# A change to a kernel

A Trainium2 kernel in raw Bass. Each change is traced through the code before it is run; then its result is given, and at the end why.

## The inputs

The reference program's inputs, by name, type and shape:

~~~text
L0_attn_x: float32 [8, 512, 256]
L0_attn_w_qkv: float32 [256, 768]
L0_attn_b_qkv: float32 [768]
L0_attn_w_out: float32 [256, 256]
L0_attn_b_out: float32 [256]
L0_ffn_wqkv: float32 [2, 256, 1536]
L0_ffn_q_scale: float32 [2, 64]
L0_ffn_k_scale: float32 [2, 64]
L0_ffn_wo: float32 [2, 512, 256]
L0_ffn_ln_g: float32 [2, 256]
L0_ffn_ln_b: float32 [2, 256]
L0_ffn_w1: float32 [2, 256, 1364]
L0_ffn_b1: float32 [2, 1364]
L0_ffn_w2: float32 [2, 682, 256]
L0_ffn_b2: float32 [2, 256]
~~~

## The kernel

This version passes the check below. Parts that the changes do not touch are left out, as marked.

~~~python
from contextlib import ExitStack
from dataclasses import dataclass
import numpy as np
import concourse.bass as bass
from concourse import mybir
F32 = mybir.dt.float32
F32R = mybir.dt.float32r
BF16 = mybir.dt.bfloat16
ALU = mybir.AluOpType
ACT = mybir.ActivationFunctionType
AX = mybir.AxisListType
P = 128
NEG = -1.0e30
MADE = 15
LN_EPS = 1e-5
NB, S, DM = 8, 512, 256
TB = S // P
KT = DM // P
AH, AD = 16, 16
HP = 4
AG = AH // HP
FH, FD = 8, 64
INNER = FH * FD
HID = 682
DEPTH = 2
def wait_apart(eng, K, sem, value):
    if not isinstance(value, int):
        value = eng.snap(eng.to_reg(value))
        eng.wait_ge(K["made"], MADE)
    eng.wait_ge(sem, value)
def constants(nc, ctx):
    sb = lambda name, shape, dt: ctx.enter_context(nc.sbuf_tensor(name, shape, dt))
    return {
# ... lines 34 to 39 left out
        "made": ctx.enter_context(nc.semaphore("const_made")),
    }
def make_constants(pool, k):
    made = k["made"]
    pool.memset(k["ident"][:, :], 0.0).then_inc(made, 1)
    pool.wait_ge(made, 1)
    pool.affine_select(out=k["ident"][:, :], in_=k["ident"][:, :], compare_op=ALU.not_equal, fill=1.0, base=0,
                       pattern=[[-1, P]], channel_multiplier=1).then_inc(made, 1)
    pool.memset(k["identb"][:, :], 0.0).then_inc(made, 1)
    pool.memset(k["window"][:, :, :], 0.0).then_inc(made, 1)
    pool.memset(k["window_sw"][:, :, :], 0.0).then_inc(made, 1)
    pool.wait_ge(made, 5)
    pool.affine_select(out=k["identb"][:, :], in_=k["identb"][:, :], compare_op=ALU.not_equal, fill=1.0, base=0,
                       pattern=[[-1, P]], channel_multiplier=1).then_inc(made, 1)
    for m, n, sign in ((k["window"], 1, -1), (k["window"], 0, 1)):
        pool.affine_select(out=m[:, n, :], in_=m[:, n, :], compare_op=ALU.is_ge, fill=NEG, base=0,
                           pattern=[[sign, P]], channel_multiplier=-sign).then_inc(made, 1)
    for at in (0, P // 2):
        pool.wait_ge(made, 8 + 4 * at // P)
        m = k["window_sw"][at:at + P // 2]
        pool.affine_select(out=m[:, 0, :], in_=m[:, 0, :], compare_op=ALU.is_ge, fill=NEG, base=at - P // 2,
                           pattern=[[1, P]], channel_multiplier=-1).then_inc(made, 1)
        pool.affine_select(out=m[:, 1, :], in_=m[:, 1, :], compare_op=ALU.is_ge, fill=NEG, base=P // 2 - at,
                           pattern=[[-1, P]], channel_multiplier=1).then_inc(made, 1)
    pool.wait_ge(made, 12)
    pool.memset(k["half"][:, :], -0.5).then_inc(made, 1)
    pool.memset(k["least"][:, 0:1], -1e-24).then_inc(made, 1)
    pool.memset(k["least"][:, 1:2], 1e-24).then_inc(made, 1)
    pool.wait_ge(made, MADE)
class Stage:
    def __init__(self, steps, ahead, opening, base, **engines):
        self.steps, self.ahead, self.opening, self.base, self.engines = steps, ahead, opening, base, engines
# ... lines 72 to 107 left out
PLACES = [
    dict(w=0, work=32768, xt=69632, Q=77888, K=98368, V=114752, rots=122944, xr=127040, negm=131136, mrow=135232,
         PT=140352, PS=156736, rr=162880, pick=166976, zt=172096, zh=180288, zl=188480, wo=196672),
    dict(w=131136, work=163968, xt=155712, Q=100416, K=0, V=16384, rots=200832, xr=94976, negm=40960, mrow=45056,
         PT=50688, PS=67072, rr=73216, pick=93696, zt=77312, zh=85504, zl=32768, wo=122944)]
class ZeroRows:
    def __init__(self, nc, ctx, rows):
        self.rows, self.tile = rows, ctx.enter_context(nc.sbuf_tensor("zero_row", [NB, DM // 4], F32))
        self.made, self.out = ctx.enter_context(nc.semaphore("zero_set")), ctx.enter_context(nc.semaphore("zero_out"))
    def set(self, dve):
        dve.memset(self.tile[:, :], 0.0).then_inc(self.made, 1)
    def store(self, sp):
        sp.wait_ge(self.made, 1)
# ... lines 121 to 125 left out
def first_attention(nc, ctx, K, at, banks, scr, w, xin, rows_out, zeros, ahead, x, w_qkv, b_qkv, w_out, b_out, dst):
    sb = lambda name, shape, dt=F32: ctx.enter_context(nc.sbuf_tensor("a_" + name, shape, dt))
    put = lambda offset, name, shape, dt=F32: at(offset, "a_" + name, shape, dt)
    sem = lambda name: ctx.enter_context(nc.semaphore("a_" + name))
# ... lines 130 to 134 left out
    part_f = put(65536, "part_f", [P, 2, S])
    qk_hi, qk_lo = put(49152, "qk_hi", [P, 4, S], F32R), put(57344, "qk_lo", [P, 4, S], F32R)
    ODD, SHIFT = 64, 63
    Q, Kk = put(77888, "Q", [P, AH // 2, S + P], F32R), put(98368, "K", [P, AH // 2, S], F32R)
    tri = put(205888, "tri", [P, 2, P], BF16)
    V = put(114752, "V", [P, TB, AH, 32])
    negm = sb("negm", [P, TB, AH])
# ... lines 142 to 148 stand in the diff
    NC = S // 32
    ot, on = put(196672, "ot", [P, NC, 32]), put(198720, "on", [P, NC, 32], F32R)
    zn, rc = put(200768, "zn", [P, NC, AD]), sb("rc", [P, NC])
    ztf = put(201792, "ztf", [P, S])
    zt = put(172096, "zt", [P, AG, S], F32R)
    xr = put(188480, "xr", [P, TB, DM])
    y, out = put(192576, "y", [P, TB, DM]), rows_out
    st, mv = sb("st", [P, TB, 6]), sb("mv", [P, TB, 2])
    ve, rs, nb, half = sb("ve", [P, TB]), sb("rs", [P, TB]), sb("nb", [P, TB]), K["half"]
    FB = banks.single[0:2]
# ... lines 159 to 163 left out
    MX = banks.double
    SC = banks.single[2:4]
# ... lines 166 to 168 left out
    x_in, front_full, front_free = sem("x_in"), sem("front_full"), sem("front_free")
    lo_done, v_done, xhi_done, xlo_done = sem("lo_done"), sem("v_done"), sem("xhi_done"), sem("xlo_done")
    parts_out = [sem(f"parts_out{n}") for n in range(2)]
# ... lines 172 to 181 left out
    out_done, stored = sem("out_done"), ahead.ready
    NF, NE = 10, 4
# ... lines 184 to 186 left out
    STEPS = parse("""
# ... lines 188 to 195 left out
    FIRST = [s for s in STEPS if s[0][0] == "f"]
    def sync(sp):
# ... lines 198 to 208 left out
        def do(name, i, b):
            if name == "f_x":
                if not isinstance(b, int):
                    sp.wait_ge(front_full, (b - 1) * NF + 2)
                    sp.dma_start(xin[:, :, :], x[b].rearrange("(t p) d -> p t d", p=P)).then_inc(x_in, 16)
            elif name == "f_qe":
                sp.wait_ge(front_free, b * NE + 1 + i)
                sp.dma_start(scr[b, 0, P * i:P * i + P], qk_hi[:, i, :].bitcast(F32)).then_inc(parts_out[i // 2], 16)
                sp.wait_ge(lo_done, b * 4 + 1 + i)
                sp.dma_start(scr[b, 1, P * i:P * i + P], qk_lo[:, i, :].bitcast(F32)).then_inc(parts_out[i // 2], 16)
            elif name == "f_load":
                wait_apart(sp, K, parts_out[i // 2], b * 64 + 64)
# ... lines 221 to 226 left out
                for t, dst_t, order in ((t0, Q, (0, 0, 1)), (t0 + 1, Kk, (0, 1, 0))):
                    for slot, part in enumerate(order):
# ... lines 229 to 232 left out
                                .then_inc(stacked[i], 16)
            elif name in ("mt", "f_mt"):
                sp.wait_ge(mrow_done, b * AG + i + 1)
                for hh in range(2):
                    at = ODD * hh + SHIFT
                    for p in range(PG):
# ... lines 239 to 247 stand in the diff
                sp.wait_ge(front_full, NB * NF)
                sp.wait_ge(stored, 16)
                ahead.first(sp)
            elif name == "nwo":
                sp.wait_ge(o_full, NB * AG)
                ahead.load_wo(sp)
            elif name == "end" and isinstance(b, int):
                sp.wait_ge(out_done, NB * TB)
                sp.dma_start(dst[NB - 1, 1:1 + S].rearrange("(t p) d -> p t d", p=P), out[:, :, :])\
                    .then_inc(ahead.last, 16)
                zeros.done(sp)
        return do
    def gpsimd(pool):
# ... lines 261 to 265 left out
        for n, at in enumerate((0, ODD)):
# ... lines 267 to 270 left out
        for n, at in enumerate((32, ODD + 32)):
            pool.memset(Kk[at:at + 32, :, :].bitcast(F32), 1.0).then_inc(stacks_set, 1)
            pool.wait_ge(stacks_set, n + 1)
        def do(name, i, b):
            if name == "xr":
                pool.wait_ge(y_done, b * TB)
                pool.dma_start(xr[:, :, :], x[b].rearrange("(t p) d -> p t d", p=P)).then_inc(xr_in, 16)
            elif name == "f_qe":
                pool.wait_ge(front_free, b * NE + 1 + i)
                pool.wait_ge(parts_out[i // 2], b * 64)
                pool.tensor_tensor(qk_lo[:, i, :], part_f[:, i % 2, :], qk_hi[:, i, :], ALU.subtract)\
                    .then_inc(lo_done, 1)
            elif name in ("ms", "f_ms"):
# ... lines 284 to 289 left out
            elif name == "z1" and i < AG - 1:
                wait_apart(pool, K, norm, b * 8 + 2 * i + 2)
                pool.tensor_copy(on[:, :, 0:AD], zn[:, :, :]).then_inc(zn_split, 1)
                pool.wait_ge(zn_split, b * 8 + 2 * i + 1)
                pool.tensor_tensor(on[:, :, AD:2 * AD], zn[:, :, :], on[:, :, 0:AD], ALU.subtract)\
# ... lines 295 to 303 left out
            elif name == "end" and not isinstance(b, int):
# ... lines 305 to 307 left out
        return do
    def scalar(act):
        nc.scalar.preload_act_table_set("natural_log_exp_and_others")
        def do(name, i, b):
            if name == "f_xe":
                for h in range(KT):
                    act.wait_ge(front_full, b * NF + h + 1)
# ... lines 315 to 320 stand in the diff
                    act.wait_ge(b_loaded, 64)
            elif name == "f_qe":
                act.wait_ge(front_full, b * NF + 3 + i)
                act.wait_ge(parts_out[i // 2], b * 64)
                nc.scalar.activation(qk_hi[:, i, :], QK_IN[i][:, :], ACT.Identity,
                                     bias=bqk[:, i:i + 1])
                act.wait_ge(lo_done, b * 4 + max(i - 1, 0))
# ... lines 328 to 332 left out
            elif name == "z3":
# ... lines 334 to 337 left out
            elif name == "end":
# ... lines 339 to 343 left out
            elif name in ("mt", "f_mt"):
# ... lines 345 to 347 left out
            elif name in ("st", "f_st"):
# ... lines 349 to 356 left out
            elif name == "ns":
                act.wait_ge(front_full, NB * NF)
                ahead.high(act, ahead_raw, i)
        return do
    def vector(dve):
# ... lines 362 to 366 left out
        def do(name, i, b):
# ... lines 368 to 389 left out
            elif name == "f_v":
                dve.wait_ge(b_loaded, 64)
                dve.wait_ge(v_set, 2)
                dve.wait_ge(front_full, b * NF + 7 + i)
# ... lines 394 to 408 left out
            elif name == "z1":
# ... lines 410 to 414 left out
                if i == AG - 1:
                    dve.wait_ge(norm, b * 8 + 2 * i + 2)
                    dve.tensor_copy(on[:, :, 0:AD], zn[:, :, :]).then_inc(zn_split, 1)
# ... lines 418 to 425 left out
            elif name == "out":
# ... lines 427 to 433 left out
                dve.bn_stats(st[:, i, :], y[:, i, :]).then_inc(stats, 1)
# ... lines 435 to 442 left out
    def tensor(pe):
# ... lines 444 to 450 left out
        def do(name, i, b):
            if name == "f_x":
                pe.wait_ge(x_in, b * 16 + 16)
                for h in range(KT):
# ... lines 455 to 459 left out
                    if isinstance(b, int):
                        pe.wait_ge(K["made"], 2)
# ... lines 462 to 464 left out
                    m.then_inc(front_full, 1)
            elif name == "f_qk":
# ... lines 467 to 481 left out
                m.then_inc(front_full, 1)
            elif name == "f_v":
# ... lines 484 to 500 left out
                m.then_inc(front_full, 1)
            elif name in ("sm", "f_sm"):
# ... lines 503 to 509 left out
                if i == 0:
                    pe.wait_ge(tri_set, 4)
                    pe.wait_ge(K["made"], MADE)
# ... lines 513 to 596 left out
                for g in range(AG):
                    pe.matmul(Y_IN[i][:, 0:DM], zt[:, g, tok], wo_hi[:, g, :],
                              start=(g == 0), stop=False)
                    m = pe.matmul(Y_IN[i][:, 0:DM], zt[:, g, tok], wo_lo[:, g, :],
                                  start=False, stop=(g == AG - 1))
                m.then_inc(y_full, 1)
        return do
# ... lines 604 to 610 stand in the diff
        self.nc, self.x, self.wqkv, self.wo_w, self.w = nc, x, wqkv, wo_w, w
        self.w_hi, self.w_lo = (t[:, :].rearrange("p (k n) -> p k n", k=KT) for t in w)
        self.wo_hi, self.wo_lo = (at(place["wo"] + 4096 * n, f"lw{lay}_wo{n}", [P, INNER // P, DM], F32R)
                                  for n in range(2))
        self.wo = at(place["rr"], f"lw{lay}_wo_raw", [P, INNER // P, DM], F32)
        self.xin = xin
        self.x_in, self.loaded, self.hi_done, self.lo_done = sem("x_in"), sem("loaded"), sem("hi_done"), sem("lo_done")
# ... lines 618 to 633 left out
    def low(self, dve, raw, n):
        dve.wait_ge(self.hi_done, n + 1)
        if n < KT:
            dve.tensor_tensor(self.w_lo[:, n, :], raw[n], self.w_hi[:, n, :], ALU.subtract).then_inc(self.lo_done, 1)
        else:
            dve.tensor_tensor(self.wo_lo[:, :, :], self.wo[:, :, :], self.wo_hi[:, :, :], ALU.subtract)\
                .then_inc(self.lo_done, 1)
def local_attention(nc, ctx, K, at, place, banks, sem, lay, before, own, ahead, rows_out, x, q_scale, k_scale, rot, dst):
    sb = lambda name, shape, dt=F32: ctx.enter_context(nc.sbuf_tensor(f"l{lay}_" + name, shape, dt))
    put = lambda spot, name, shape, dt=F32, off=0: at(place[spot] + off, f"l{lay}_" + name, shape, dt)
    w_hi, w_lo, wo_hi, wo_lo, xin, x_in = own.w_hi, own.w_lo, own.wo_hi, own.wo_lo, own.xin, own.x_in
# ... lines 645 to 656 left out
    pick = put("pick", "pick", [P, 2, P], F32R)
# ... lines 658 to 662 left out
    zt = put("zt", "zt", [P, INNER // P, S])
    zh, zl = put("zh", "zh", [P, INNER // P, S], F32R), put("zl", "zl", [P, INNER // P, S], F32R)
    xr, out = put("xr", "xr", [P, TB, DM]), rows_out
    FB = [banks.double[0][:, n, :] for n in range(2)]
    MX = [banks.double[1][:, n, :] for n in range(2)]
    SC = banks.single[0:2]
    OB, SB = banks.single[2:4]
    YB = [OB, SB]
    base, end = lay * NB, lay * NB + NB
# ... lines 672 to 674 left out
    front_full, hi_done = sem("front_full"), sem("hi_done")
# ... lines 676 to 685 left out
    xr_in, stored = sem("xr_in"), ahead.ready
    NF, QK_AT, T_AT, V_AT = 22, 2, 10, 18
    FREED = V_AT
    PAIRS, UNITS = FH // 2, FH // 2 * TB // 2
    STEPS = parse("""
        f_x:0 f_xe:0 st:0 sm:4 f_qk:0 f_qe:0 st:1 f_qk:1 ps:0 f_qe:1 f_iv:0 f_qk:2 sm:5 f_qe:2 st:2 f_qk:3
        f_qe:3 sm:6 pv:0 f_qk:4 f_iv:1 f_qe:4 f_qk:5 f_qe:5 sm:7 sv:0 z:0 st:3 f_qk:6 ps:1 f_iv:2 f_qe:6 zn:0
        mt:1 f_qk:7 f_qe:7 st:4 f_iv:3 pv:1 st:5 ps:2 sv:1 z:1 st:6 zn:1 f_t:0 f_te:0 zs:0 pv:2 sv:2 f_sm:0
        f_t:1 zs:1 z:2 f_te:1 st:7 zn:2 f_sm:1 f_t:2 pv:3 f_te:2 f_sm:2 ps:3 f_t:3 sv:3 f_te:3 f_sm:3 xr:0 zs:2
        z:3 f_v:0 zn:3 zs:3 f_v:1 f_v:2 f_mt:0 f_v:3 out:0""")
# ... lines 696 to 702 stand in the diff
                    sp.wait_ge(signal, count)
                for w in range(2):
                    for c in range(2):
                        sp.dma_start(rots[:, w, c, :, :], rot[w, c].rearrange("(t p) d -> p t d", p=P))\
                            .then_inc(rots_in, 16)
            elif name == "f_x":
                if not isinstance(b, int):
                    sp.wait_ge(front_full, (b - 1) * NF + 2)
                    sp.wait_ge(own.ready, 16 * NB - 16)
                    sp.wait_ge(own.last, 16)
                    sp.dma_start(xin[:, :, :], x[b - base].rearrange("(t p) d -> p t d", p=P)).then_inc(x_in, 16)
            elif name == "xr":
                sp.wait_ge(y_done, b * TB)
                sp.wait_ge(own.ready, 16 * NB - 16)
                sp.wait_ge(own.last, 16)
                sp.dma_start(xr[:, :, :], x[b - base].rearrange("(t p) d -> p t d", p=P)).then_inc(xr_in, 16)
            elif name == "nw":
# ... lines 720 to 725 stand in the diff
                sp.wait_ge(y_done, end * TB)
                sp.dma_start(dst[NB - 1, 1:1 + S].rearrange("(t p) d -> p t d", p=P), out[:, :, :])\
                    .then_inc(ahead.last, 16)
        return do
# ... lines 730 to 735 stand in the diff
                pool.wait_ge(*before.tables)
                pool.memset(ones[:, :], 1.0).then_inc(pick_zero, 1)
                pool.memset(pick[:, :, :].bitcast(F32), 0.0).then_inc(pick_zero, 1)
                pool.wait_ge(pick_zero, 2 * lay + 2)
                for hh in range(2):
                    for pp in range(2):
                        r = FD * hh + LOW * pp
                        pool.memset(pick[r:r + 1, pp, :].bitcast(F32), 1.0).then_inc(pick_set, 1)
                pool.wait_ge(pick_set, 4 * lay + 4)
            elif name == "f_qe":
# ... lines 746 to 749 left out
            elif name == "f_iv":
# ... lines 751 to 758 left out
            elif name == "ps":
# ... lines 760 to 763 left out
            elif name == "zs":
# ... lines 765 to 770 left out
            elif name == "nz":
                pool.wait_ge(front_full, end * NF)
                ahead.zero(pool)
            elif name == "nm":
                ahead.mix(pool)
        return do
    def scalar(act):
# ... lines 778 to 785 stand in the diff
                        .then_inc(hi_done, 1)
            elif name == "f_qe":
                w = i % 2
                act.wait_ge(front_full, b * NF + QK_AT + i + 1)
                if not (isinstance(b, int) and i < 2):
                    act.wait_ge(ss_raw, b * 8 + i - 1)
                nc.scalar.activation(sq[:, w, :], FB[w][:, :], ACT.Square).then_inc(sq_done, 1)
            elif name == "f_iv":
# ... lines 794 to 804 left out
            elif name == "f_v":
                if isinstance(b, int) and i == 0:
                    act.wait_ge(*before.values)
                act.wait_ge(front_full, b * NF + V_AT + i + 1)
                nc.scalar.activation(V[:, i, :], FB[i % 2][:, :], ACT.Identity).then_inc(v_done, 1)
            elif name == "f_te":
                if isinstance(b, int) and i == 0:
                    act.wait_ge(*before.queries)
                for w, dst_t in enumerate((QH, KH)):
                    act.wait_ge(front_full, b * NF + T_AT + 2 * i + w + 1)
                    nc.scalar.activation(dst_t[:, i, 0:S], FB[w][:, :], ACT.Identity).then_inc(hi_done, 1)
            elif name in ("mt", "f_mt"):
                act.wait_ge(mt_full, b * 2 + i + 1)
                nc.scalar.activation(mrow[:, i, 0:S], SB[:, :], ACT.Identity).then_inc(mrow_done, 1)
            elif name == "st":
# ... lines 820 to 841 left out
    def vector(dve):
# ... lines 843 to 855 left out
        def do(name, i, b):
            if name == "rot":
                rotary_factors()
            elif name == "set":
                dve.wait_ge(*before.queries)
                dve.wait_ge(*before.values)
# ... lines 862 to 911 left out
            elif name == "out":
                dve.wait_ge(xr_in, b * 16 + 16)
                dve.wait_ge(own.ready, 16 * NB - 16)
                dve.wait_ge(own.last, 16)
# ... lines 916 to 923 left out
    def tensor(pe):
# ... lines 925 to 935 left out
        def do(name, i, b):
            if name == "banks":
                pe.wait_ge(*before.scores)
            elif name == "f_x":
                pe.wait_ge(x_in, (b - base) * 16 + 16)
                if isinstance(b, int):
                    pe.wait_ge(*before.front)
                for h in range(KT):
# ... lines 944 to 948 left out
                    m.then_inc(front_full, 1)
            elif name == "f_qk":
                w, tok = i % 2, slice(P * (i // 2), P * (i // 2) + P)
                pe.wait_ge(own.lo_done, KT)
# ... lines 953 to 961 left out
                m.then_inc(front_full, 1)
            elif name == "f_t":
                pe.wait_ge(rotated, b * 8 + 8)
                for w in range(2):
# ... lines 966 to 969 left out
                    m.then_inc(front_full, 1)
            elif name == "f_v":
# ... lines 972 to 979 left out
                m.then_inc(front_full, 1)
            elif name in ("sm", "f_sm"):
# ... lines 982 to 984 left out
                if name == "f_sm" and i == 0 and isinstance(b, int):
                    pe.wait_ge(*before.maxima)
# ... lines 987 to 996 left out
            elif name in ("mt", "f_mt"):
# ... lines 998 to 1001 left out
                elif name == "f_mt":
                    pe.wait_ge(*before.sums)
# ... lines 1004 to 1063 left out
            elif name == "out":
                pe.wait_ge(zl_done, b * PAIRS + PAIRS)
                pe.wait_ge(own.lo_done, KT + 1)
# ... lines 1067 to 1075 left out
    left = Left(front=(v_done, end * TB), maxima=(max_done, 2 * end * UNITS), scores=(exp_done, 2 * end * UNITS),
                sums=(y_done, end * TB), queries=(sc_full, 2 * end * UNITS))
    return Stage(STEPS, FIRST, FIRST, base, sync=sync, gpsimd=gpsimd, scalar=scalar, vector=vector, tensor=tensor), left
class FeedForwardWeights:
    def __init__(self, nc, ctx, lay, at, place, w, h, x, ln_g, ln_b, w1_w, b1_w, w2_w, b2_w):
        sem = lambda name: ctx.enter_context(nc.semaphore(f"mw{lay}_" + name))
        sb = lambda name, shape: ctx.enter_context(nc.sbuf_tensor(f"mw{lay}_" + name, shape, F32))
        self.nc, self.h, self.x = nc, h, x
        self.ln_g, self.ln_b, self.w1_w, self.b1_w, self.w2_w, self.b2_w = ln_g, ln_b, w1_w, b1_w, w2_w, b2_w
        self.NF = HID // P
# ... lines 1086 to 1089 left out
        put = lambda spot, off, name, shape, dt=F32: at(place[spot] + off, f"mw{lay}_" + name, shape, dt)
# ... lines 1091 to 1095 left out
        self.w2 = put("work", 11776, "w2", [P, NT, DM])
# ... lines 1097 to 1100 left out
        self.mix_set, self.hi_done, self.lo_done = sem("mix_set"), sem("hi_done"), sem("lo_done")
# ... lines 1102 to 1106 left out
    def load(self, sp):
        NF, NT, TAIL, AT, b1 = self.NF, self.NT, self.TAIL, self.AT, self.b1
# ... lines 1109 to 1115 left out
        for at in (0, AT):
            sp.dma_start(self.w2[at:at + TAIL, NF, :], self.w2_w[full:HID]).then_inc(self.w2_loaded, 16)
        sp.dma_start(self.w2[TAIL:TAIL + 1, NF, :], self.b2_w.unsqueeze(0)).then_inc(self.w2_loaded, 16)
# ... lines 1119 to 1125 left out
    def zero(self, pool):
        pool.memset(self.w2[:, self.NF, :], 0.0).then_inc(self.w2_zero, 1)
        pool.memset(self.mix_raw[:, :, :], 0.0).then_inc(self.mix_zero, 1)
    def mix(self, pool):
        NF, TAIL, AT, MIX = self.NF, self.TAIL, self.AT, self.MIX
# ... lines 1131 to 1134 left out
    def high(self, act, n):
# ... lines 1136 to 1139 left out
        else:
# ... lines 1141 to 1146 left out
            copy(self.w2_hi[:, 0:NF, :], self.w2[:, 0:NF, :], ACT.Copy).then_inc(self.hi_done, 1)
            copy(self.w2_hi[0:MIX, NF, :], self.w2[0:MIX, NF, :], ACT.Copy).then_inc(self.hi_done, 1)
    def low(self, dve, n):
        gam = self.gam
        if n < KT:
            dve.wait_ge(self.hi_done, n + 1)
            dve.scalar_tensor_tensor(out=self.w_lo[:, n, :], in0=self.w_raw[:, n, :], scalar=gam[:, n:n + 1],
                                     in1=self.w_hi[:, n, :], op0=ALU.mult, op1=ALU.subtract).then_inc(self.lo_done, 1)
        else:
            for k in range(KT):
                dve.wait_ge(self.hi_done, KT + k + 1)
                dve.scalar_tensor_tensor(out=self.mix_lo[:, k, :], in0=self.mix_raw[:, k, :], scalar=gam[:, k:k + 1],
                                         in1=self.mix_hi[:, k, :], op0=ALU.mult, op1=ALU.subtract)\
                    .then_inc(self.lo_done, 1)
            dve.wait_ge(self.hi_done, 2 * KT + 2)
            NF, MIX = self.NF, self.MIX
            dve.tensor_tensor(self.w2_lo[:, 0:NF, :], self.w2[:, 0:NF, :], self.w2_hi[:, 0:NF, :], ALU.subtract)\
                .then_inc(self.lo_done, 1)
            dve.tensor_tensor(self.w2_lo[0:MIX, NF, :], self.w2[0:MIX, NF, :], self.w2_hi[0:MIX, NF, :], ALU.subtract)\
                .then_inc(self.lo_done, 1)
def feed_forward(nc, ctx, K, at, place, raw_at, banks, sem, lay, before, own, ahead, rows_out, x, residual, dst):
    sb = lambda name, shape, dt=F32: ctx.enter_context(nc.sbuf_tensor(f"m{lay}_" + name, shape, dt))
    put = lambda spot, off, name, shape, dt=F32: at(place[spot] + off, f"m{lay}_" + name, shape, dt)
    last = residual is not None
    base, end = lay * NB, lay * NB + NB
    NF, TAIL, AT, MIX, NT = own.NF, own.TAIL, own.AT, own.MIX, own.NT
    w_raw, mix_raw, b1, bet, h, h_in = own.w_raw, own.mix_raw, own.b1, own.bet, own.h, own.h_in
    w_hi, w_lo, mix_hi, mix_lo, w2_hi, w2_lo = own.w_hi, own.w_lo, own.mix_hi, own.mix_lo, own.w2_hi, own.w2_lo
    if ahead is not None:
        ahead_raw = at(raw_at, f"m{lay}_ahead_raw", [P, KT, 3 * INNER], F32)
    hn = put("work", 32256, "hn", [P, TB, DM])
    st, mv = sb("st", [P, TB, 6]), sb("mv", [P, TB, 2])
# ... lines 1179 to 1183 left out
    xr = put("work", 4096, "xr", [P, TB, DM])
# ... lines 1185 to 1190 left out
    WB = [b[:, :].rearrange("p (t d) -> p t d", t=2) for b in banks.single[2:4]]
# ... lines 1192 to 1194 left out
    normed, turned, hi_done, lo_done = sem("normed"), sem("turned"), sem("hi_done"), sem("lo_done")
    w1_done, gate_done, hid_done = sem("w1_done"), sem("gate_done"), sem("hid_done")
    upper_done, lower_done, tail_done = sem("upper_done"), sem("lower_done"), sem("tail_done")
    w2_done, y_done, xr_in, res_in, stored = (
        sem("w2_done"), sem("y_done"), sem("xr_in"), sem("res_in") if last else None,
        sem("stored") if last else ahead.ready)
    last_stored = sem("last_stored") if last else ahead.last
# ... lines 1202 to 1205 left out
    STEPS = parse("""
        f_n:0 w1:2 h:2 f_m:0 w2:0 w1:3 w2:1 w1:4 h:3 h:4 f_in:0 xr:0 f_t:0 w1:5 w2:2 h:5 w2:3 w2:4 f_te:0 w2:5
        y:0 f_w1:0 f_h:0 f_w1:1 fin:0 f_h:1""")
    FIRST = [s for s in STEPS if s[0] in ("f_n", "f_m", "f_in", "f_t", "f_te", "f_w1", "f_h")]
    def sync(sp):
        def do(name, i, b):
            if name == "f_in":
                sp.wait_ge(normed, b * TB)
                sp.wait_ge(own.ready, 16 * NB - 16)
                sp.wait_ge(own.last, 16)
                own.load_h(sp, b - base)
            elif name == "banks":
                sp.wait_ge(own.lo_done, 2 * KT + 2)
                sp.wait_ge(bias_full, lay + 1)
            elif name == "xr":
                sp.wait_ge(y_done, b * TB)
                sp.wait_ge(own.ready, 16 * NB - 16)
                sp.wait_ge(own.last, 16)
                sp.dma_start(xr[:, :, :], x[b - base, 1:1 + S].rearrange("(t p) d -> p t d", p=P))\
                    .then_inc(xr_in, 16)
                if last:
# ... lines 1227 to 1232 stand in the diff
                sp.wait_ge(stored, 16)
                ahead.first(sp)
            elif name == "nwo":
                sp.wait_ge(w2_done, end * NT)
                ahead.load_wo(sp)
            elif name == "fin" and isinstance(b, int):
                if last:
                    sp.wait_ge(out_done, NB * TB)
                else:
                    sp.wait_ge(y_done, end * TB)
                sp.dma_start(dst[NB - 1].rearrange("(t p) d -> p t d", p=P), out[:, :, :])\
# ... lines 1244 to 1247 left out
    def gpsimd(pool):
        def do(name, i, b):
            if name == "set":
                pool.wait_ge(*before.queries)
                pool.memset(hid_hi[:, NF, :].bitcast(F32), 1.0).then_inc(ones_set, 1)
            elif name == "f_n":
# ... lines 1254 to 1260 left out
            elif name in ("h", "f_h") and i < NF:
# ... lines 1262 to 1264 left out
            elif name == "xr" and last:
                pool.wait_ge(xr_in, b * 16 + 16)
                pool.wait_ge(res_in, (b - base) * 16 + 16)
                pool.tensor_tensor(xr[:, :, :], xr[:, :, :], res[:, :, :], ALU.add).then_inc(res_done, 1)
# ... lines 1269 to 1280 left out
            elif name == "fin" and last:
                pool.wait_ge(stored, 16 * NB - 16)
        return do
    def scalar(act):
        def do(name, i, b):
# ... lines 1286 to 1310 left out
            elif name in ("h", "f_h"):
                rows = P if i < NF else TAIL
                act.wait_ge(hid_done, b * NT + i + 1)
                if name == "f_h" and isinstance(b, int) and i == 0:
                    act.wait_ge(*before.queries)
                if not isinstance(b, int) or b > 0:
                    act.wait_ge(w2_done, b * NT + (i + 1 - NT if name == "f_h" else 0))
# ... lines 1318 to 1324 left out
    def vector(dve):
        def do(name, i, b):
            if name == "w":
                dve.wait_ge(bias_full, lay + 1)
                dve.wait_ge(own.loaded, 80)
# ... lines 1330 to 1336 left out
            elif name == "f_n":
# ... lines 1338 to 1340 left out
                for t in range(TB):
                    dve.bn_stats(st[:, t, :], h[:, t, :]).then_inc(stats, 1)
# ... lines 1343 to 1346 left out
            elif name == "f_te":
                for k in range(KT):
                    dve.wait_ge(hi_done, b * KT + k + 1)
                    dve.tensor_tensor(ht_lo[:, k, :], FB[k][:, :], ht_hi[:, k, :], ALU.subtract)\
                        .then_inc(lo_done, 1)
# ... lines 1352 to 1368 left out
            elif name == "y":
                if not last:
                    dve.wait_ge(xr_in, b * 16 + 16)
                    dve.wait_ge(own.ready, 16 * NB - 16)
                    dve.wait_ge(own.last, 16)
# ... lines 1374 to 1389 left out
            elif name == "fin" and last:
                dve.wait_ge(rstd2_done, 2 * (b - base) + 2)
                dve.wait_ge(own.ready, 16 * NB - 16)
                dve.wait_ge(own.last, 16)
# ... lines 1394 to 1397 left out
            elif name == "ns":
                ahead.low(dve, [ahead_raw[:, k, :] for k in range(KT)], i)
        return do
    def tensor(pe):
# ... lines 1402 to 1405 left out
        def do(name, i, b):
            if name == "banks":
                pe.wait_ge(*before.sums)
            elif name == "w":
                pe.wait_ge(*before.maxima)
                pe.wait_ge(own.mix_set, 2)
                pe.wait_ge(own.loaded, 80)
# ... lines 1413 to 1422 left out
            elif name == "f_t":
                pe.wait_ge(normed, b * TB + TB)
                if isinstance(b, int):
                    pe.wait_ge(*before.front)
                for k in range(KT):
                    if not isinstance(b, int):
                        pe.wait_ge(lo_done, b * KT + k - 1)
                    for t in range(TB):
                        m = pe.transpose(FB[k][:, P * t:P * t + P], hn[:, t, P * k:P * k + P],
# ... lines 1432 to 1439 stand in the diff
                        pe.wait_ge(bias_done, 2 * lay + 2)
                    else:
                        pe.wait_ge(*before.scores)
                pe.wait_ge(hid_done, b * NT + max(i - 1, 0))
                if i < NF:
                    for f in range(KT):
                        if i == 0 and f == KT - 1:
                            pe.wait_ge(lo_done, b * KT + KT)
# ... lines 1448 to 1456 left out
            elif name == "w2":
                if i == 0:
                    pe.wait_ge(own.lo_done, 2 * KT + 2)
# ... lines 1460 to 1482 left out
    left = Left(front=(lo_done, end * KT), maxima=(hid_done, end * NT - 1), scores=(hid_done, end * NT),
                sums=(y_done, end * TB), queries=(w1_done, end * NT), values=(w1_done, end * NT),
                tables=(w2_done, end * NT))
    return Stage(STEPS, FIRST, (), base, sync=sync, gpsimd=gpsimd, scalar=scalar, vector=vector, tensor=tensor), left
def rotary():
# ... lines 1488 to 1491 left out
    freqs = np.concatenate([freqs, freqs], -1)
    base = (half + np.float32(0.4 * FD)) / np.float32(1.4 * FD)
    power = (t - np.float32(S // 2)) / np.float32(P // 2)
    scale = base[None, :].astype(np.float64) ** power[:, None].astype(np.float64)
    scale = np.concatenate([scale, scale], -1)
    cos, sin = np.cos(freqs.astype(np.float64)), np.sin(freqs.astype(np.float64))
# ... lines 1498 to 1533 stand in the diff
         "L0_ffn_q_scale", "L0_ffn_k_scale", "L0_ffn_wo", "L0_ffn_ln_g", "L0_ffn_ln_b", "L0_ffn_w1", "L0_ffn_b1",
         "L0_ffn_w2", "L0_ffn_b2", "rot"]
def program(nc, t, out):
    dram = lambda name, shape: nc.dram_tensor(name, shape, F32, kind="Internal").ap()
    scr = dram("qk_parts", [NB, 2, 4 * P, S])
    after_first = dram("after_first", [NB, S + 1, DM])
    after_attn = [dram(f"after_attn{i}", [NB, S + 1, DM]) for i in range(DEPTH)]
    after_layer = dram("after_layer", [NB, S + 1, DM])
    with ExitStack() as ctx:
        K = constants(nc, ctx)
        zeros = ZeroRows(nc, ctx, after_attn)
        banks = Banks(nc, ctx)
        start = -(-nc.sbuf_base // 32) * 32
        ctx.enter_context(nc.sbuf_tensor("room", [P, ROOM // 4], F32))
        at = lambda offset, name, shape, dt: nc.alloc_sbuf_tensor_at(name, shape, dt, offset=start + offset)
        xin, rows_out = at(24576, "xin", [P, TB, DM], F32), at(28672, "rows_out", [P, TB, DM], F32)
        w = [[at(PLACES[i]["w"] + 12288 * n, f"w{i}{n}", [P, KT * 3 * INNER], F32R) for n in range(2)]
# ... lines 1551 to 1557 left out
        stage, left = first_attention(nc, ctx, K, at, banks, scr, w[0], xin, rows_out, zeros, local[0], t["L0_attn_x"],
# ... lines 1559 to 1561 left out
        for i in range(DEPTH):
            stage, left = local_attention(nc, ctx, K, at, PLACES[i], banks, shared(nc, ctx, "l_", local_sems), i, left,
                                          local[i], feed[i], rows_out, inputs[i][:, 1:], t["L0_ffn_q_scale"][i],
                                          t["L0_ffn_k_scale"][i], t["rot"], after_attn[i])
            stages.append(stage)
            last = i == DEPTH - 1
            stage, left = feed_forward(nc, ctx, K, at, PLACES[i], None if last else PLACES[i + 1]["work"] + 16384, banks,
                                       shared(nc, ctx, "m_", feed_sems), i, left, feed[i],
# ... lines 1570 to 1597 left out
~~~

## The check

Each version is built for the chip and then run in the instruction-level simulator with its race detector on. The run must end, and the outputs must be finite and agree with the reference within bounds. A version can fail by a data race, a semaphore race, a deadlock, NaN or inf, wrong values, a read of memory that it has not written, or a refusal by the build. The simulator fills memory that was never written with NaN and refuses most reads of bytes that still belong to an earlier tile.

## Change 1, to the kernel above

~~~diff
--- before.py
+++ after.py
@@ -142,7 +142,7 @@
     mrow = put(122944, "mrow", [HP, AG, S], F32R)
     QOFF = [0, 512, 896, 1152]
     PT = put(131136, "PT", [P, 2, HP, 1280])
-    ahead_raw = [t[:, 0:3, :].rearrange("p m s -> p (m s)").bitcast(F32) for t in (qk_hi, qk_lo)]
+    ahead_raw = [put(offset, f"ahead{k}", [P, 3 * INNER])[:, :] for k, offset in enumerate((40960, 69632))]
     room = PT[:, 0].rearrange("p h q -> p (h q)")
     w_raw = room[:, 0:KT * 3 * DM].rearrange("p (k n) -> p k n", k=KT)
     wo = room[:, KT * 3 * DM:KT * 3 * DM + AG * DM].rearrange("p (g n) -> p g n", g=AG)
@@ -239,9 +239,6 @@
                         sp.dma_start(Q[at:at + 1, PG * i + p, 0:S].bitcast(F32),
                                      mrow[2 * p + hh:2 * p + hh + 1, i, :].bitcast(F32)).then_inc(m_in[i], 16)
             elif name == "nw":
-                for n in range(2):
-                    sp.wait_ge(parts_out[n], NB * 64)
-                sp.wait_ge(lo_done, NB * 4)
                 ahead.load(sp, ahead_raw)
                 zeros.store(sp)
             elif name == "nx":
@@ -315,6 +312,7 @@
                     nc.scalar.activation(xt_hi[:, h, :], FB[h][:, :], ACT.Identity)\
                         .then_inc(xhi_done, 1)
                 if isinstance(b, int):
+                    act.wait_ge(K["made"], MADE)
                     for kt in range(KT):
                         act.wait_ge(w_loaded[kt], 16)
                         nc.scalar.activation(w_hi[:, kt, :], w_raw[:, kt, :], ACT.Copy).then_inc(w_split, 1)
@@ -604,7 +602,7 @@
     left = Left(front=(max_done, NB * MU), maxima=(max_done, NB * MU), scores=(y_done, NB * TB),
                 sums=(exp_done, 2 * NB * EU), queries=(sc_full, 2 * NB * EU), values=(o_full, NB * AG),
                 tables=(o_full, NB * AG), rots=((m_in[0], NB * 64), (m_in[1], NB * 64)))
-    return Stage(STEPS, FIRST, FIRST, 0, sync=sync, gpsimd=gpsimd, scalar=scalar, vector=vector, tensor=tensor), left
+    return Stage(STEPS, FIRST, FIRST + [("nw", 0)], 0, sync=sync, gpsimd=gpsimd, scalar=scalar, vector=vector, tensor=tensor), left
 class LocalWeights:
     def __init__(self, nc, ctx, lay, at, place, w, xin, x, wqkv, wo_w):
         sem = lambda name: ctx.enter_context(nc.semaphore(f"lw{lay}_" + name))
@@ -696,7 +694,7 @@
     FIRST = [s for s in STEPS if s[0][0] == "f"]
     def sync(sp):
         def do(name, i, b):
-            if name == "rot":
+            if name == "rl":
                 sp.dma_start(scales[:, 0, :], q_scale.partition_broadcast(P)).then_inc(rots_in, 16)
                 sp.dma_start(scales[:, 1, :], k_scale.partition_broadcast(P)).then_inc(rots_in, 16)
                 for signal, count in before.rots:
@@ -720,6 +718,7 @@
                 sp.wait_ge(front_full, end * NF)
                 ahead.load(sp)
             elif name == "nx":
+                sp.wait_ge(front_full, end * NF)
                 sp.wait_ge(stored, 16)
                 ahead.load_h(sp, 0)
             elif name == "out" and isinstance(b, int):
@@ -730,6 +729,7 @@
     def gpsimd(pool):
         def do(name, i, b):
             if name == "edge":
+                pool.wait_ge(own.lo_done, KT)
                 pool.memset(xt_hi[:, 1, 0:1].bitcast(F32), 0.0).then_inc(small, 1)
                 pool.memset(xt_lo[:, 1, 0:1].bitcast(F32), 0.0).then_inc(small, 1)
             elif name == "pick":
@@ -778,8 +778,9 @@
         def do(name, i, b):
             if name == "tab":
                 nc.scalar.preload_act_table_set("natural_log_exp_and_others")
-                act.wait_ge(K["made"], MADE)
             elif name == "f_xe":
+                if isinstance(b, int):
+                    act.wait_ge(own.lo_done, KT)
                 for h in range(KT):
                     act.wait_ge(front_full, b * NF + h + 1)
                     nc.scalar.activation(xt_hi[:, h, h:S + h], FB[h][:, :], ACT.Identity)\
@@ -1227,6 +1228,7 @@
                     sp.dma_start(res[:, :, :], residual[b - base, 1:1 + S]
                                  .rearrange("(t p) d -> p t d", p=P)).then_inc(res_in, 16)
             elif name == "nw":
+                sp.wait_ge(*before.sums)
                 ahead.load(sp, [ahead_raw[:, k, :] for k in range(KT)])
             elif name == "nx":
                 sp.wait_ge(normed, end * TB)
@@ -1432,8 +1434,10 @@
                                          K["ident"][:, :])
                     m.then_inc(turned, 1)
             elif name in ("w1", "f_w1"):
-                if i == 0:
+                if i == NF:
                     pe.wait_ge(own.lo_done, 2 * KT)
+                elif i == 0:
+                    pe.wait_ge(own.lo_done, KT)
                     pe.wait_ge(lo_done, b * KT + 1)
                 if name == "f_w1" and isinstance(b, int):
                     if i == 0:
@@ -1498,36 +1502,27 @@
     return np.stack([np.stack([cos * scale, sin * scale]), np.stack([cos / scale, sin / scale])]).astype(np.float32)
 JOINS = [
     parse("""
-        nw:0 sm:27 st:8 mt:2 st:9 pv:0 st:10 sm:28 sm:29 st:11 sm:30 st:12 ns:0 ms:2 sm:31 z0:0 st:13 xr:0 st:14 mt:3
-        ms:3 z1:0 pv:1 nx:0 st:15 st:16 st:17 ms:4 st:18 ns:1 st:19 z2:0 st:20 st:21 ms:5 z0:1 st:22 z1:1 z3:0 st:23 pv:2
-        ms:6 z2:1 ms:7 z0:2 z1:2 pv:3 z0:3 z3:1 z2:2 z1:3 z3:2 z2:3 z3:3 nwo:0 ns:2 out:0 out:1 out:2 out:3 end:0
-        +rot:0 +tab:0 +edge:0 +set:0 +pick:0
-        +f_x:0 +f_xe:0 +f_qk:0 +f_qe:0 +f_qk:1 +f_qe:1 +f_iv:0 +f_qk:2 +f_qe:2 +f_qk:3
-            +f_qe:3 +f_qk:4 +f_iv:1 +f_qe:4 +f_qk:5 +f_qe:5 +f_qk:6 +f_iv:2 +f_qe:6
-            +f_qk:7 +f_qe:7 +f_iv:3 +f_t:0 +f_te:0 +f_sm:0
-            +f_t:1 +f_te:1 +f_sm:1 +f_t:2 +f_te:2 +f_sm:2 +f_t:3 +f_te:3 +f_sm:3
-            +f_v:0 +f_v:1 +f_v:2 +f_mt:0 +f_v:3 +banks:0"""),
+        nx:0 +rl:0 sm:27 st:8 mt:2 st:9 pv:0 st:10 sm:28 ns:0 sm:29 st:11 sm:30 st:12 ns:1 ms:2 sm:31 +edge:0 z0:0 st:13
+        xr:0 st:14 mt:3 +f_x:0 ms:3 z1:0 pv:1 +f_xe:0 st:15 st:16 +rot:0 +f_qk:0 st:17 +f_qe:0 ms:4 st:18 +f_qk:1 st:19
+        +f_qe:1 z2:0 st:20 +f_iv:0 st:21 +f_qk:2 ms:5 z0:1 st:22 +f_qe:2 z1:1 z3:0 st:23 +f_qk:3 pv:2 +f_qe:3 ms:6 z2:1
+        +f_iv:1 ms:7 z0:2 z1:2 +f_qk:4 pv:3 +f_qe:4 z0:3 z3:1 +f_qk:5 z2:2 z1:3 z3:2 z2:3 +f_qe:5 +f_iv:2 z3:3 +f_qk:6
+        nwo:0 out:0 +f_qe:6 out:1 +f_qk:7 out:2 out:3 +f_qe:7 +f_iv:3 end:0 +pick:0 +set:0 ns:2 +f_t:0 +f_te:0 +f_sm:0
+        +f_t:1 +f_te:1 +f_sm:1 +f_t:2 +f_te:2 +f_sm:2 +f_t:3 +f_te:3 +f_sm:3 +f_v:0 +f_v:1 +f_v:2 +f_mt:0 +f_v:3
+        +banks:0"""),
     parse("""
-        nw:0 st:0 sm:4 st:1 ps:0 sm:5 st:2 sm:6 pv:0 sm:7 sv:0 z:0 st:3 ps:1 nz:0 zn:0
-            mt:1 st:4 pv:1 st:5 ps:2 sv:1 z:1 st:6 zn:1 zs:0 ns:0 pv:2 sv:2 nx:0
-            zs:1 z:2 st:7 zn:2 pv:3 ps:3 nm:0 sv:3 zs:2 ns:1 xr:0
-            z:3 zn:3 zs:3 ns:2 out:0 +set:0
-        +f_n:0 +f_m:0 +w:0 +f_t:0 +f_te:0 +f_w1:0 +f_h:0 +f_w1:1 +f_h:1 +banks:0"""),
+        nx:0 nz:0 xr:0 nw:0 st:0 sm:4 +f_n:0 st:1 ps:0 sm:5 st:2 sm:6 pv:0 +f_m:0 sm:7 sv:0 z:0 st:3 ps:1 zn:0 mt:1 +f_t:0 st:4
+        +f_te:0 pv:1 st:5 ps:2 sv:1 z:1 nm:0 +w:0 st:6 zn:1 zs:0 ns:0 pv:2 sv:2 zs:1 z:2 st:7 zn:2 pv:3 ps:3 +set:0 sv:3
+        zs:2 ns:1 z:3 zn:3 zs:3 +f_w1:0 +f_w1:1 ns:2 out:0 +f_h:0 +f_h:1 +banks:0 +nw:0"""),
     parse("""
-        nw:0 w1:2 h:2 w2:0 w1:3 w2:1 w1:4 h:3 h:4 xr:0 w1:5 w2:2 h:5 nx:0 ns:0 ns:1 w2:3 w2:4 w2:5 nwo:0
-            y:0 fin:0 ns:2
-        +rot:0 +tab:0 +edge:0 +set:0 +pick:0
-        +f_x:0 +f_xe:0 +f_qk:0 +f_qe:0 +f_qk:1 +f_qe:1 +f_iv:0 +f_qk:2 +f_qe:2 +f_qk:3
-            +f_qe:3 +f_qk:4 +f_iv:1 +f_qe:4 +f_qk:5 +f_qe:5 +f_qk:6 +f_iv:2 +f_qe:6
-            +f_qk:7 +f_qe:7 +f_iv:3 +f_t:0 +f_te:0 +f_sm:0
-            +f_t:1 +f_te:1 +f_sm:1 +f_t:2 +f_te:2 +f_sm:2 +f_t:3 +f_te:3 +f_sm:3
-            +f_v:0 +f_v:1 +f_v:2 +f_mt:0 +f_v:3 +banks:0"""),
+        nx:0 +rl:0 w1:2 +edge:0 h:2 ns:0 w2:0 w1:3 ns:1 +f_x:0 +f_xe:0 w2:1 +rot:0 w1:4 h:3 +f_qk:0 h:4 xr:0 +f_qe:0 w1:5
+        +f_qk:1 +tab:0 +f_qe:1 w2:2 h:5 +f_iv:0 +f_qk:2 w2:3 +f_qe:2 +f_qk:3 w2:4 +f_qe:3 +f_iv:1 w2:5 +f_qk:4 nwo:0 y:0
+        +f_qe:4 fin:0 +f_qk:5 +f_qe:5 +f_iv:2 ns:2 +pick:0 +set:0 +f_qk:6 +f_qe:6 +f_qk:7 +f_qe:7 +f_iv:3 +f_t:0 +f_te:0
+        +f_sm:0 +f_t:1 +f_te:1 +f_sm:1 +f_t:2 +f_te:2 +f_sm:2 +f_t:3 +f_te:3 +f_sm:3 +f_v:0 +f_v:1 +f_v:2 +f_mt:0 +f_v:3
+        +banks:0"""),
     parse("""
-        nw:0 st:0 sm:4 st:1 ps:0 sm:5 st:2 sm:6 pv:0 sm:7 sv:0 z:0 st:3 ps:1 nz:0 zn:0
-            mt:1 st:4 pv:1 st:5 ps:2 sv:1 z:1 st:6 zn:1 zs:0 ns:0 pv:2 sv:2 nx:0
-            zs:1 z:2 st:7 zn:2 pv:3 ps:3 nm:0 sv:3 zs:2 ns:1 xr:0
-            z:3 zn:3 zs:3 ns:2 out:0 +set:0
-        +f_n:0 +f_m:0 +w:0 +f_t:0 +f_te:0 +f_w1:0 +f_h:0 +f_w1:1 +f_h:1 +banks:0"""),
+        nx:0 nz:0 xr:0 nw:0 st:0 sm:4 +f_n:0 st:1 ps:0 sm:5 st:2 sm:6 pv:0 +f_m:0 sm:7 sv:0 z:0 st:3 ps:1 zn:0 mt:1 +f_t:0 st:4
+        +f_te:0 pv:1 st:5 ps:2 sv:1 z:1 nm:0 +w:0 st:6 zn:1 zs:0 ns:0 pv:2 sv:2 zs:1 z:2 st:7 zn:2 pv:3 ps:3 +set:0 sv:3
+        zs:2 ns:1 z:3 zn:3 zs:3 +f_w1:0 +f_w1:1 ns:2 out:0 +f_h:0 +f_h:1 +banks:0"""),
     parse("""w1:2 h:2 w2:0 w1:3 w2:1 w1:4 h:3 h:4 xr:0 w1:5 w2:2 h:5 w2:3 w2:4 w2:5 y:0 fin:0"""),
 ]
 NAMES = ["L0_attn_x", "L0_attn_w_qkv", "L0_attn_b_qkv", "L0_attn_w_out", "L0_attn_b_out", "L0_ffn_wqkv",
~~~

### Trace

1. The diff, in order.
 - First attention: `ahead_raw` leaves `qk_hi`/`qk_lo` for two new tiles of 1536 fp32 (6144 B) at 40960 and 69632.
 - Its `nw` loses the waits on `parts_out` and `lo_done`.
 - First `f_xe`: act waits `K["made"]` for MADE. The same wait leaves local `tab`.
 - `("nw", 0)` joins the opening of the first stage.
 - Local sync: `rot` becomes `rl`. `nx` gains `front_full >= end*NF`.
 - Local `edge` (pool) and the first `f_xe` (act) wait for `own.lo_done >= KT`.
 - Feed-forward `nw` waits `before.sums`.
 - `w1`: the wait 2*KT moves from i == 0 to i == NF; i == 0 waits KT.
 - JOINS: next-stage steps are interleaved into the tails.

2. Bytes of the new raw tiles. 40960+6144 = 47104, below `qk_hi` at 49152. 69632+6144 = 75776, above the end of `part_f` (65536+4096 = 69632) and below `Q` at 77888. The first stage's `w_hi`, `w_lo`, `xt` are in left-out lines. The space 0..24576 can hold them (2*6144+2*4096 = 20480), and `ns` waits `front_full >= NB*NF` before it writes there, which fits; the printed lines show no tile of the first stage on the new bytes. That part stays unseen.

3. Removed waits in `nw`. They guarded DMA writes over `qk_hi`/`qk_lo`, which are no longer targets. Does another reuse lose cover? Local `work` (32768..69632) overlaps them and is now written during the first stage's tail. Local `f_x` on pe waits `before.front` = `max_done >= NB*MU`. The maxima need the stacks, the stack loads on sp wait `parts_out[...] >= b*64+64`, and each lo DMA waits `lo_done`. Act's local work starts after the pe signal, so the chain covers those bytes.

4. `nw` at the opening. `ahead.load(sp, ahead_raw)` runs after batch 0's front steps on sp. `zeros.store` waits `made >= 1`; where `set` is called is left out, but it needs only a dve memset. `raw[n]` remains a 2-D fp32 AP of [P, 1536], as `low` uses it. The names `a_ahead0` and `a_ahead1` are new. FIRST is a list, so the concatenation is legal.

5. Does local `xt` (69632) overwrite raw tile 1 too soon? Its readers are act `high` and dve `low`. `low` increments `lo_done` once for n = 0 and once for n = 1, so KT = 2 means both are read. `edge` and `f_xe` wait for exactly that. Dve writes `xt_lo` after act's `hi_done`, so it is covered by the same wait. `work` over raw tile 0 follows through pe `f_qk`, which waits `own.lo_done, KT`.

6. Join 0, `+rl:0` before `mt:2`, `mt:3`. Could sp wait for its own later DMAs? `before.rots` names only `m_in[0]` and `m_in[1]`, at 8*64. Each group gets 2*2 DMAs of 16 = 64 per batch. Groups 0 and 1 come from front steps, because the join holds only `mt:2` and `mt:3`. `rots` is 4096 B at 122944, which is mrow groups 0 and 1 (2048 B each); groups 2 and 3 begin at 127040. No overlap and no cycle.

7. Join 0, queues. `nx` waits `front_full` and `stored >= 16`, both reachable. Act and dve meet `ns:0`, `ns:1` before `+f_xe`. Pool meets `+edge` after `ms:2`; `ns:1` stands before `ms:2` in every queue, so `edge` cannot hold up its own producer. `sm:31` precedes `+f_x`, so `max_done` can be reached. Local FB is `double[0]`, the first stage's MX; whether pv or z also uses it is in left-out lines. `Left` names only the maxima as its last use.

8. `ns:2` now follows `+f_qe`/`+f_iv`. The raw wo is at `rr` = 162880..166976, loaded after `o_full >= NB*AG`. Local work ends at 69632 and `pick` begins at 166976. Local out waits `own.lo_done, KT+1`. The wo raw bytes stay intact as far as printed tiles go.

9. Join 0 has no `tab`; the first stage already preloads `natural_log_exp_and_others`. In join 2, `+tab` follows `w1:5`, and `+f_iv:0` comes after it. `h:5` follows `tab`. Its activation is hidden. The Trainium skill's page "ScalarE: Activation LUTs" says the back end normally puts a load before each activation that needs one, so a preload costs time, not values. Removing the MADE wait from `tab` is covered by the wait in act's first `f_xe`, earlier on that queue.

10. Join 1, sp: `nx`, `xr:0`, `nw`. The new `front_full` wait replaces the one formerly met in `nw`. `xr:0` waits `y_done >= b*TB`, the previous batch's reads, plus stored rows; no dependence on the current tail. `nz` waits `front_full` itself.

11. Join 1, pe: `+w:0` before `st:7` waits `max_done >= 2*end*UNITS`. Are maxima made in `st`? The first stage has 32 `sm` and 24 `st` steps, with MU as a count separate from EU; local has MX for `sm`. `sm:7` is already past, so the wait can be met. `+set:0` waits `sc_full` and stands after `st:7`. `+f_w1:1` waits `before.scores` (exp_done), also after `st:7`. `+f_t` waits `v_done >= end*TB`, closed in the front.

12. `w1` count. Feed-forward `lo_done`: `ns:0` 1, `ns:1` 2, `ns:2` adds 2 then 2, total 6. `f_w1:0` waits 2, and `ns:1` is earlier in the join. `ns:2` is later on act/dve, which the old 4 would have needed. i == NF = 5 waits 4 before the tail chunk, the one that uses mix. `w2:0` waits 6. The i < NF branch falls in left-out lines; its bias cover is `bias_done`.

13. Feed-forward `+nw`: writes 163968+16384 = 180352..192640, over local 0's `zh`/`zl` (180288..196672). `before.sums` is `y_done >= end*TB`, after pe's last read of them. JOINS[3] has no `+nw`, so `ahead` None is never called. The old `nw` ran beside the feed-forward tail without a wait, so the tail does not use these bytes; whether the loop's front does is not shown.

14. Join 2: `+rl` writes 200832..204928 during the tail. `Left` of feed-forward gives no `rots`. wo_lo of layer 0 (200768..204864) was last read before `y_done`, on which sp waited in `+nw`. Layer 1's `xt` 155712 and `work` 163968 lie above layer 0's `w`, `work`, Q and K; printed feed-forward tiles sit in `work` 32768..69120.

15. Join 2 deadlock question: pool meets `+edge` before `h:2`, while `lo_done` needs `ns:1`, after `h:2` and `w1:3`. Pe's `w1:3` waits `hid_done >= b*NT+2`, so chunks 0 and 1. Pool's `h:0` and `h:1` precede `edge`. Act's `h:2` waits `w2_done >= b*NT`, met earlier. The steady order has `w1:4` before `h:3`, so two hidden chunks may be pending and `w1:3` need not have pool's `h:2`. `w2:0` needs chunk 0. No cycle appears.

16. Weighing. No certain failure is found. The riskiest new access is local 0's `xt` write over raw tile 1 at 69632, closed by `act.wait_ge(own.lo_done, KT)` and its twin in `edge`. What remains is possible rather than shown: hidden tiles under 40960/69632, or a hidden bank use of `double[0]` in the first tail, either a data race. The forecast is a pass.

Verdict before the run: it passes the check (chance of passing: 73 in 100).

### Result

The version passed the check. It also gave the right result on a Trainium2 chip.

## Why change 1 passed

A near version failed with a data race:

~~~text
RaceCondition: Single-core race (core 0)
READ(a_ahead1_91) without proper synchronization with prior op WRITE(l0_xt0_100) which is Pool instruction #261, but this READ is only synchronized with Pool instructions through #257.
Prior Instruction I-1076 :  PL Memset out=[dt.float32@l0_xt0_100_set+513:[[1026, 128], [1, 1]]] mode=Const constant=0  update:S[l_small]++1
Current Instruction I-2268 : ACT Activation wait:S[lw0_loaded]>=32 out=[dt.float32r@w00_51_set+1536:[[3072, 128], [1, 1536]]] in=[dt.float32@a_ahead1_91_set:[[1536, 128], [1, 1536]], 0, 1, 0] func=ActivationFunctionType.Copy  update:S[lw0_hi_done]++1
~~~

From that version to this one (the hunks that bear on the fault; 4 others are left out):

~~~diff
--- before.py
+++ after.py
@@ -729,4 +730,5 @@
         def do(name, i, b):
             if name == "edge":
+                pool.wait_ge(own.lo_done, KT)
                 pool.memset(xt_hi[:, 1, 0:1].bitcast(F32), 0.0).then_inc(small, 1)
                 pool.memset(xt_lo[:, 1, 0:1].bitcast(F32), 0.0).then_inc(small, 1)
@@ -778,4 +780,6 @@
                 nc.scalar.preload_act_table_set("natural_log_exp_and_others")
             elif name == "f_xe":
+                if isinstance(b, int):
+                    act.wait_ge(own.lo_done, KT)
                 for h in range(KT):
                     act.wait_ge(front_full, b * NF + h + 1)
~~~

In the first tail, `ahead1` lies at 69632..75776 and the next stage's `xt` begins at 69632. `+edge` and `+f_xe` now stand in that tail, so they could overwrite raw weights that `high` and `low` still have to read.

The near version's message shows this: Pool #261, the memset of `l0_xt0` at element 513 (`xt_hi[:, 1, 0:1]`), races with the ACT copy that reads `a_ahead1` after `lw0_loaded` reaches 32. There `edge` had no wait. This version adds `pool.wait_ge(own.lo_done, KT)`. By the code, `low` waits `hi_done >= n + 1`, reads `raw[n]`, and increments `lo_done` once for each n below KT. The value 2 therefore means that act's and dve's reads of both raw tiles have completed.

The twin `act.wait_ge(own.lo_done, KT)` in `f_xe` keeps the larger ACT write of `xt_hi` behind the same reads. The message does not name that pair.

The waits add no cycle in the first tail: `ns:0` and `ns:1` stand before `+edge`. In the third join `+edge` comes before both. The pass shows that their act and dve work does not need Pool's later steps.

The rule, from message and code: a write into reused bytes must be ordered after the last reader's completion, here by a wait on that reader's semaphore or on a signal sent behind such a wait.

The trace in hindsight. The forecast was right. Step 5 decided it, and step 16 named the same access and wait.

Step 14 is false in "printed feed-forward tiles sit in `work` 32768..69120": the printed feed-forward tile `ahead_raw` lies at 180352..192640, as step 13 itself computed.

Step 15 is incomplete. For `h:2` on act it gives only the `w2_done` wait, but `act.wait_ge(hid_done, b * NT + i + 1)` also asks for b*NT + 3. Who increments `hid_done` is left out; if Pool's `h:2` did, `+edge` would close a cycle. The pass settles that doubt.

Steps 2, 7 and 13 rested partly on left-out lines (first-stage tiles, bank use of `double[0]`, the feed-forward front). The pass found no race there.

To carry over. When next-stage steps move into a tail, check each write to reused bytes, small edge memsets on another engine included, for a wait on the last reader of the raw tile there, and check that this wait's producers do not need later steps of the waiting queue.
